# A change to a kernel

A Trainium2 kernel in raw Bass. Each change is traced through the code before it is run; then its result is given, and at the end why.

## The inputs

From the reference program:

~~~python
kernel_name = 'mk_xattn_ffn_d2_seqx_r8_2553f0'
~~~

The reference program's inputs, by name, type and shape:

~~~text
x: float32 [16, 64, 256]
ctx_512: float32 [16, 64, 64]
L0_ffn_router_w: float32 [8, 256]
L0_ffn_gate_w: float32 [8, 512, 256]
L0_ffn_up_w: float32 [8, 512, 256]
L0_ffn_down_w: float32 [8, 256, 512]
L1_xattn_Wq: float32 [2048, 256]
L1_xattn_w_kc_q: float32 [16, 128, 192]
L1_xattn_w_kc_kv: float32 [16, 128, 64]
L1_xattn_W_qr: float32 [16, 192, 64]
L1_xattn_W_kr: float32 [16, 64, 64]
L1_xattn_Wo: float32 [256, 2048]
L1_ffn_weight: float32 [256, 256]
L1_ffn_scale: float32 [256]
L1_ffn_expert_masks: float32 [32, 256, 256]
L1_ffn_router_w: float32 [32, 256]
~~~

## The kernel

This version passes the check below. Parts that the changes do not touch are left out, as marked.

~~~python
from contextlib import ExitStack
import numpy as np
import concourse.bass as bass
from concourse import mybir
F32, F32R, BF16, I32, U32 = mybir.dt.float32, mybir.dt.float32r, mybir.dt.bfloat16, mybir.dt.int32, mybir.dt.uint32
ALU, ACT, AX = mybir.AluOpType, mybir.ActivationFunctionType, mybir.AxisListType
P = 128
NT = 8
H = 256
S = 64
NPAIR = 16
NKV = 8
HD = 8
KVW = 2 * 2 * 4 * S
KV_TILE = KVW + 2 * NKV * 2 * (HD + 1)
EPS = 1e-5
# ... lines 17 to 24 stand in the diff
PACK = 4
B_BITS = 3
NPAIR_D = NE_D + NT - 1
NGROUP = 5
PAY = 2 * H
FIRST_ROWS = 5
NH = 16
NU = NH // 2
KD = 128
QD = 192
NUNIT = 6
F_W = 4 * H + 2 * QD + 2 * S
R_W = 2 * QD + P
FOLD_BANKS = ((7, 0, 1, 3),) + 3 * ((4, 5, 6, 7), (0, 1, 2, 3)) + ((4, 5, 6, 7),)
FOLD_SLOT = (7, 6, 0, 1, 2, 3, 4, 5)
MASKS_EACH = 4
UNITS = [(0, 0), (0, 1), (2, 0), (2, 1), (1, 0), (1, 1)]
SBUF_BASE, SBUF_END = 16512, 229344
C_IOTA, C_ROW, C_TILE, C_KCOS, C_KSIN, C_QCOS = 0, 128, 129, 137, 201, 265
C_W = C_QCOS + 3 * 2 * S
Q_SCALE = float(np.float32(1.0) / np.sqrt(np.float32(HD)))
class Chain:
    def __init__(self, eng, sem):
        self.eng, self.sem, self.base, self.n = eng, sem, 0, 0
    def __call__(self, ins):
        self.n += 1
        ins.then_inc(self.sem, 1)
        self.eng.wait_ge(self.sem, self.base + self.n)
    def enter(self, i, per):
        self.start = self.base + self.n
        self.base, self.n = self.start + i * per, 0
    def leave(self, trips, per):
        assert self.n == per, (self.n, per)
        self.base, self.n = self.start + trips * per, 0
class Routing:
    def __init__(self, sb, s, n_e, n_blk, choices):
# ... lines 61 to 64 left out
        self.top_i = sb(f"top_i{s}", [P, NT, 8], U32)
# ... lines 66 to 76 left out
        self.owner = sb(f"owner{s}", [P, n_blk], U32)
def build(nc, x, ctx_in, cst_in, sel_in, kv_in, router_w, ffn_w, fold_in,
          weight_t, scale, masks_t, router_dt, out):
    with ExitStack() as ctx:
        places = {}
        place = [SBUF_BASE]
        def sb(name, shape, dt=F32):
            n = int(np.prod(shape[1:])) * (2 if dt == BF16 else 4)
            at = place[0]
            place[0] = (at + n + 31) // 32 * 32
            places[name] = at
            return nc.alloc_sbuf_tensor_at(name, shape, dt, offset=at)
# ... lines 89 to 92 left out
        bank = [ctx.enter_context(nc.psum_tensor(f"bank{i}", [P, 512], F32)) for i in range(8)]
# ... lines 94 to 100 left out
        var = sb("var", [P, NT])
        half_bits = sb("half_bits", [P, NT], I32)
        rstd = sb("rstd", [P, NT])
        root_tmp = sb("root_tmp", [P, 2, NT])
        identf = sb("identf", [P, P])
        ones = sb("ones", [P, P])
        ones_b = sb("ones_b", [P, P], BF16)
        before = sb("before", [P, P], BF16)
        row_max = sb("row_max", [P, 4, NT])
        gate = sb("gate", [P, 2, NT])
        slot = sb("slot", [P, NBLK], U32)
        less_mean_q = sb("less_mean_q", [P, NT])
        kvr_place = place[0]
        kvr = sb("kvr", [P, NT, 2, S])
        rot = sb("rot", [P, 2 * NT, S])
        kvr2 = sb("kvr2", [P, 2 * NT, S])
        kvrT = sb("kvrT", [P, NT * P])
        b_place = place[0]
        raw = [sb(f"raw{i}", [P, 3, 4 * H]) for i in range(2)]
        w_sum = [sb(f"w_sum{i}", [P, 3]) for i in range(2)]
        w_sum2 = sb("w_sum2", [P, 3])
        magic = sb("magic", [P, 1])
        less_magic = sb("less_magic", [P, 1])
        w_rec = [sb(f"w_rec{i}", [P, 3]) for i in range(2)]
        w_mean = sb("w_mean", [P, NE, 3])
        W = sb("W", [P, NE, 3, 4 * H], BF16)
        r_raw = sb("r_raw", [NE, H])
        rT = sb("rT", [P, 2, NE])
        RB = Routing(sb, "_b", NE, NBLK, 2)
# ... lines 130 to 137 stand in the diff
        hs = [sb(f"hs{i}", [P, 6]) for i in range(4)]
        slot_part = sb("slot_part", [P, 2, NT, NBLK], BF16)
        slot_of = sb("slot_of", [P, 2, NBLK])
        spare = sb("spare", [P, NBLK])
        slot_f = sb("slot_f", [P, 2, NBLK])
        a_place = place[0]
        qn = [sb(f"qn{i}", [P, H]) for i in range(2)]
        rstd_q = sb("rstd_q", [P, NT])
        kv = sb("kv", [P, NT, KV_TILE])
        negsel = sb("negsel", [96, 4, 512], BF16)
        qT = [sb(f"qT{i}", [P, 2, P]) for i in range(2)]
        mx = sb("mx", [P, 4, 8])
        mx_rest = sb("mx_rest", [P, 32])
        mx_parts = sb("mx_parts", [P, 3, 32], BF16)
        mxT = [sb(f"mxT{i}", [96, P], BF16) for i in range(2)]
        pnat = [sb(f"pnat{i}", [P, 512]) for i in range(4)]
        pT = [sb(f"pT{i}", [P, 512]) for i in range(4)]
        o_sb = sb("o_sb", [P, 512])
        den_rec = sb("den_rec", [P, NPAIR, 2])
        att = sb("att", [P, H])
        raw.append(sb("raw2", [P, 3, 4 * H]))
        assert place[0] <= SBUF_END
        place[0] = a_place
        place[0] = a_place
        xq32 = sb("xq32", [P, NT, H])
        xrow = sb("xrow", [P, NT, XROW], BF16)
        xg = [sb(f"xg{i}", [P, XROW], BF16) for i in range(4)]
        xgT = [sb(f"xgT{i}", [P, H], BF16) for i in range(2)]
        relu = [sb(f"relu{i}", [P, FF]) for i in range(2)]
        hid = [sb(f"hid{i}", [P, FF]) for i in range(4)]
# ... lines 168 to 237 left out
        top_i_d = sb("top_i_d", [P, NT, 8], U32)
# ... lines 239 to 243 left out
        slot_u = sb("slot_u", [P, NT], U32)
        slot_lo = sb("slot_lo", [P, NT], U32)
        slot_block = sb("slot_block", [P, NT], U32)
# ... lines 247 to 252 left out
        pair_bi = sb("pair_bi", [P, 8 * NGROUP // PACK], U32)
# ... lines 254 to 257 left out
        owner_d = sb("owner_d", [P, NT], U32)
        final_at = sb("final_at", [P, NT - 1], U32)
# ... lines 260 to 277 left out
        x_rows = nc.dram_tensor("x_rows", (NT * P, XROW // 2), U32).ap()
# ... lines 279 to 291 left out
        dve_chain, pool_chain = sem("dve_chain"), sem("pool_chain")
# ... lines 293 to 298 left out
        gap_ready, gate_exp, hot_ready, counted = sem("gap_ready"), sem("gate_exp"), sem("hot_ready"), sem("counted")
        spots_ready, owner_summed, owner_ready = sem("spots_ready"), sem("owner_summed"), sem("owner_ready")
        block_e_ready = sem("block_e_ready")
        gathered = [sem(f"gathered{i}") for i in range(4)]
        xg_turned, xgT_ready, block_w_ready, gu_ready, hid_scaled = (sem(n) for n in ("xg_turned", "xgT_ready", "block_w_ready", "gu_ready", "hid_scaled"))
        h_scale_ready, relu_ready = sem("h_scale_ready"), sem("relu_ready")
        hid_done, runs_ready, h_turned, hT_ready, y_ready, y_copied = (sem(n) for n in ("hid_done", "runs_ready", "h_turned", "hT_ready", "y_ready", "y_copied"))
        y_stored = [sem(f"y_stored{i}") for i in range(2)]
        slot_parts_ready, slot_summed, slot_ready = (sem(n) for n in ("slot_parts_ready", "slot_summed", "slot_ready"))
        x2_ready, XNT_split = sem("x2_ready"), sem("XNT_split")
        scales_q_ready, XN_acted = sem("scales_q_ready"), sem("XN_acted")
        kv_rotated, kv_turned, kvrT_ready = sem("kv_rotated"), sem("kv_turned"), sem("kvrT_ready")
        f_loaded = [sem(f"f_loaded{u}") for u in range(NU)]
        A_split, A_copied, A_less, M_copied = sem("A_split"), sem("A_copied"), sem("A_less"), sem("M_copied")
        A_ready, A_done = (sem(n) for n in ("A_ready", "A_done"))
        V_done, M_ready, M_done = (sem(n) for n in ("V_done", "M_ready", "M_done"))
        q_ready, roped_ready, keyed, qrT_ready = (sem(n) for n in ("q_ready", "roped_ready", "keyed", "qrT_ready"))
        s_ready, s_less, s_exp, prob_ready = (sem(n) for n in ("s_ready", "s_less", "s_exp", "prob_ready"))
        prob_turned, probT_ready, c_ready, ctxT_ready = (sem(n) for n in ("prob_turned", "probT_ready", "c_ready", "ctxT_ready"))
        o_ready, x3_ready, pe_waited, first_half = sem("o_ready"), sem("x3_ready"), sem("pe_waited"), sem("first_half")
        d_loaded, wT_ready, WE_ready = (sem(n) for n in ("d_loaded", "wT_ready", "WE_ready"))
        rd_summed, rd_ready, x3_turned, xT_ready = (sem(n) for n in ("rd_summed", "rd_ready", "x3_turned", "xT_ready"))
        l_ready, l_copied, hot_d_ready, counted_d = (sem(n) for n in ("l_ready", "l_copied", "hot_d_ready", "counted_d"))
        scales_ready, l_summed, centred, x_tok_stored = (sem(n) for n in ("scales_ready", "l_summed", "centred", "x_tok_stored"))
        pairs_ready, one_hots_ready, one_hots_summed, owner_d_ready = (
            sem(n) for n in ("pairs_ready", "one_hots_ready", "one_hots_summed", "owner_d_ready"))
        var_ready, root_ready = sem("var_ready"), sem("root_ready")
        sorted_back = [sem(f"sorted_back{b}") for b in range(4, NT)]
        acc_cleared = sem("acc_cleared")
# ... lines 328 to 334 stand in the diff
            y, v, (a, b) = rstd[:, lo:hi], var[:, lo:hi], (root_tmp[:, i, lo:hi] for i in range(2))
            link(dve.tensor_scalar(half_bits[:, lo:hi], v.bitcast(I32), 1, None, ALU.arith_shift_right))
            link(dve.tensor_scalar(y.bitcast(I32), half_bits[:, lo:hi], -1.0, float(0x5F3759DF), ALU.mult, ALU.add))
            for _ in range(3):
                link(dve.tensor_tensor(a, y, y, ALU.mult))
                link(dve.scalar_tensor_tensor(b, a, -0.5, v, ALU.mult, ALU.mult))
                link(dve.scalar_tensor_tensor(y, b, 1.5, y, ALU.add, ALU.mult))
        def positions(dve, link, R, start, nth, B):
            n = R.choices * NT
            link(dve.tensor_tensor(R.base[:], R.base[:], start[:, None, :].to_broadcast([P, NT, R.n_e]), ALU.add))
            for k in range(R.choices):
                link(dve.tensor_tensor(R.picked[:], R.hot[:, k], R.base[:], ALU.mult))
                link(dve.tensor_reduce(R.pos[:, 0, k * NT:(k + 1) * NT], R.picked[:], AX.X, ALU.add))
            pos, lo, blk = (R.pos[:, i, :] for i in range(3))
            link(dve.tensor_copy(R.pos_i[:], pos))
            link(dve.tensor_scalar(R.pos_i[:], R.pos_i[:], 7, None, ALU.arith_shift_right))
            link(dve.tensor_copy(blk, R.pos_i[:]))
            link(dve.scalar_tensor_tensor(lo, blk, -float(P), pos, ALU.mult, ALU.add))
            link(dve.tensor_tensor(R.of_block[:, 0], blk[:, :, None].to_broadcast([P, n, R.n_blk]),
                                   cst[:, None, C_IOTA:C_IOTA + R.n_blk].to_broadcast([P, n, R.n_blk]), ALU.is_equal))
            for k in range(R.choices):
                c = slice(k * NT, (k + 1) * NT)
                dve.tensor_tensor(R.of_block[:, 1, c], R.of_block[:, 0, c],
                                  cst[:, C_TILE:C_TILE + NT, None].to_broadcast([P, NT, R.n_blk]), ALU.mult)
            dve.tensor_scalar(R.of_block[:, 2], R.of_block[:, 0], cst[:, C_ROW:C_ROW + 1], None, ALU.mult)
            dve.tensor_tensor(R.at_row[:], lo[:, :, None].to_broadcast([P, n, P]),
                              cst[:, None, C_IOTA:C_IOTA + P].to_broadcast([P, n, P]), ALU.is_equal).then_inc(spots_ready, 1)
            dve.wait_ge(owner_summed, nth)
            dve.tensor_copy(R.owner[:], B[:, 0:R.n_blk]).then_inc(owner_ready, 1)
# ... lines 364 to 403 left out
        def _(sp):
            def load_x(c):
                sp.dma_start(X[:, 2 * c:2 * c + 2, :], x.rearrange("(t p) d -> p t d", p=P)[:, 2 * c:2 * c + 2, :]).then_inc(rows_in[c], 16)
            def load_kv(t):
                sp.dma_start(kv[:, t, :], kv_in[t]).then_inc(kv_loaded[t % 4], 16)
            def load_expert(e):
                sp.dma_start(raw[e % 3][:].rearrange("p m n -> p (m n)"), ffn_w[e]).then_inc(raw_loaded[e % 3], 16)
            load_x(0)
            load_kv(0)
            sp.dma_start(negsel[:].bitcast(F32).rearrange("p a n -> p (a n)"), sel_in).then_inc(sel_loaded, 16)
            load_expert(0)
            for c in range(1, NT // 2):
                load_x(c)
            load_kv(1)
            load_expert(1)
            load_kv(2)
            load_expert(2)
            sp.dma_start(cst[:], cst_in).then_inc(cst_loaded, 16)
            sp.dma_start(ctx_sb[:].rearrange("p b d -> p (b d)"), ctx_in).then_inc(ctx_loaded, 16)
            sp.dma_start(r_raw[:], router_w).then_inc(r_loaded, 16)
            for e in range(3, NE):
                load_kv(e)
                sp.wait_ge(raw_used, e - 2)
                load_expert(e)
            def load_fold(u):
                sp.dma_start(folds[u][:], fold_in[u]).then_inc(f_loaded[u], 16)
            sp.wait_ge(raw_used, NE)
            load_fold(0)
            load_fold(5)
            sp.wait_ge(xrow_ready, 1)
            sp.dma_start(x_rows.rearrange("(t p) d -> p t d", p=P), xrow[:].bitcast(U32)).then_inc(xrow_stored, 16)
            sp.wait_ge(logits_ready, 1)
            sp.wait_ge(kvrT_ready, 2)
            sp.wait_ge(xrow_stored, 16)
            for n, u in enumerate((1, 2, 3, 4, 6)):
# ... lines 439 to 445 stand in the diff
                    sp.dma_start(yg[:, 2 * c:2 * c + 2, k, :], y_by_tile[:, k, 2 * c:2 * c + 2]).then_inc(rows_in[c], 16)
            sp.wait_ge(M_ready, 1)
            load_fold(NU - 1)
            sp.wait_ge(x2_ready, NT)
            sp.wait_ge(M_ready, 5)
            for dst, src in ((w_raw[:].rearrange("p k o -> p (k o)"), weight_t), (o_scale[:], scale), (rdT[:].rearrange("p k e -> p (k e)"), router_dt)):
                sp.dma_start(dst, src).then_inc(d_loaded, 16)
            for u in range(NU):
                sp.wait_ge(keyed, 2 * u + 4)
                lo = MASKS_EACH * FOLD_SLOT[u]
                hi = lo + MASKS_EACH
                sp.dma_start(WE[:, lo:hi], masks_t[lo:hi].rearrange("e p n -> p e n")).then_inc(f_loaded[u], 16)
            for t in range(NT):
                sp.wait_ge(centred, t + 1)
                sp.dma_start(x_tok[t * P:(t + 1) * P, :], pay[:, t, :]).then_inc(x_tok_stored, 16)
        @block.gpsimd
        def _(pool):
            link = Chain(pool, pool_chain)
            link(pool.memset(identf[:], 0.0))
            pool.affine_select(out=identf[:], in_=identf[:], compare_op=ALU.not_equal, fill=1.0, base=0,
                               pattern=[[-1, P]], channel_multiplier=1).then_inc(consts_built, 1)
            pool.memset(ones[:], 1.0).then_inc(consts_built, 1)
            link(pool.memset(ident[:], 0.0))
            pool.affine_select(out=ident[:], in_=ident[:], compare_op=ALU.not_equal, fill=1.0, base=0,
                               pattern=[[-1, P]], channel_multiplier=1).then_inc(consts_built, 1)
            pool.memset(ones_b[:], 1.0).then_inc(bconsts_built, 1)
            link(pool.memset(before[:], 0.0))
            pool.affine_select(out=before[:], in_=before[:], compare_op=ALU.is_ge, fill=1.0, base=0,
                               pattern=[[-1, P]], channel_multiplier=1).then_inc(bconsts_built, 1)
# ... lines 475 to 491 left out
            for j in range(NBLK + 8):
                if 7 <= j < NBLK + 7:
                    b = j - 7
                    pool.wait_ge(h_scale_ready, b + 1)
                    pool.tensor_scalar(hid[b % 4][:], hid[b % 4][:], hs[b % 4][:, 4:5], MAGIC, ALU.mult, ALU.add).then_inc(hid_scaled, 1)
                if 4 <= j < NBLK:
                    pool.wait_ge(xgT_ready, j - 2)
                    pool.wait_ge(gathered[j % 4], 16 * (j // 4))
                if j < NBLK:
                    pool.indirect_dma_start(out=xg[j % 4][:].bitcast(U32), out_offset=None, in_=x_rows,
                                            in_offset=bass.IndirectOffsetOnAxis(ap=RB.owner[:, j:j + 1], axis=0)).then_inc(gathered[j % 4], 16)
                if j == 8:
                    pool.wait_ge(slot_ready, 1)
                if j >= 8:
                    b = j - 8
                    pool.wait_ge(y_copied, b + 2)
                    pool.indirect_dma_start(out=y_rows, out_offset=bass.IndirectOffsetOnAxis(ap=slot[:, b:b + 1], axis=0),
                                            in_=y[b % 2][:], in_offset=None).then_inc(y_stored[b % 2], 16)
# ... lines 510 to 536 left out
        def _(pe):
# ... lines 538 to 645 left out
                                          XN[:, 2 * h + t, k * P:(k + 1) * P], identf[:])
                mm.then_inc(XN_turned, 1)
            pe.wait_ge(r_ready, 1)
            for t in range(NT):
                pe.wait_ge(XNT_ready, t // 2 + 1)
                for k in range(2):
                    mm = pe.matmul(bank[3][:, 64 + t * NE:64 + (t + 1) * NE], XNT[:, k, t * P:(t + 1) * P], rT[:, k, :],
                                   start=k == 0, stop=k == 1)
            mm.then_inc(logits_ready, 1)
            pe.wait_ge(hot_ready, 1)
            count(pe, RB.hot_b, NE, bank[4], counted)
            sort(pe, RB, bank[5], 1)
            pe.wait_ge(block_e_ready, 1)
            pe.wait_ge(owner_ready, 1)
            pe.sem_inc(h_turned, 2)
            def turn_rows(j, q, r):
                pe.wait_ge(gathered[r], 16 * q + 16)
                pe.wait_ge(xgT_ready, j + 1)
                for k in range(2):
                    mm = pe.transpose(bank[0].bitcast(BF16)[:, k * P:(k + 1) * P], xg[r][:, k * P:(k + 1) * P], ident[:])
                mm.then_inc(xg_turned, 1)
            def expert_of(j):
                return pe.value_load(block_ei[0:1, bass.ds(j, 1)], min_val=0, max_val=NE - 1)
            def run_of(i):
                return pe.value_load(run_e[0:1, bass.ds(i, 1)], min_val=0, max_val=(1 << 3 * RUN) - 1)
            def in_run(word, k):
                return (word >> (3 * k)) & (NE - 1)
            def gate_up(j, par, e):
                pe.wait_ge(xgT_ready, j + 2)
                pe.wait_ge(hid_done, j + 1)
                for k in range(2):
                    for m in range(2):
                        mm = pe.matmul(bank[1 + 2 * m + par][:], xgT[par][:, k * P:(k + 1) * P],
                                       W[:, bass.ds(e, 1), m, k * FF:(k + 1) * FF].rearrange("p a i -> p (a i)"), start=k == 0, stop=k == 1)
                mm.then_inc(gu_ready, 1)
            def turn_hidden(j, r):
                pe.wait_ge(hid_scaled, j + 1)
                for k in range(4):
                    mm = pe.transpose(bank[5][:, k * P:(k + 1) * P], hid[r][:, k * P:(k + 1) * P], identf[:])
                mm.then_inc(h_turned, 1)
            def down(j, par, e):
                pe.wait_ge(hT_ready, j + 2)
                pe.wait_ge(y_copied, j + 1)
                for k in range(4):
                    mm = pe.matmul(bank[6][:, 0:H], hidT[par][:, k * P:(k + 1) * P],
                                   W[:, bass.ds(e, 1), 2, k * H:(k + 1) * H].rearrange("p a o -> p (a o)"), start=k == 0, stop=k == 3)
                mm.then_inc(y_ready, 1)
            def fold_queries(u):
                pe.wait_ge(f_loaded[u], 16)
                for c in range(2):
                    at = bank[FOLD_BANKS[u][c]]
                    if u == 2:
                        pe.wait_ge(*((A_split, 2), (M_done, 1))[c])
                    elif u == 3:
                        pe.wait_ge(A_split, 3 + c)
                    elif u > 3:
                        pe.wait_ge(A_copied, 2 * (u - 4) + c + 1)
                    for h in range(2):
                        mm = pe.matmul(at[:, h * QD:(h + 1) * QD], f_wq[u][:, h, c * P:(c + 1) * P],
                                       f_kcq[u][:, h, :], start=True, stop=True)
                    mm.then_inc(A_ready, 1)
            def fold_values(u):
                at = bank[FOLD_BANKS[u][2]]
                if u >= 3:
                    pe.wait_ge(V_done, u - 1)
                if u == 3:
                    pe.wait_ge(M_done, 2)
                if u > 3:
                    pe.wait_ge(M_copied, 2 * (u - 3))
                for h in range(2):
                    pe.matmul(at[h * S:(h + 1) * S, 0:H], f_kv[u][:, h, :], f_wo[u][:, h, :], start=True, stop=True)
            def fold_keys(u):
                at = (bank[FOLD_BANKS[u][3]][:, 0:2 * P], bank[FOLD_BANKS[u][2]][:, 2 * P:4 * P])
                if u == 1:
                    pe.wait_ge(A_split, 1)
                elif u in (2, 3):
                    pe.wait_ge(M_done, u - 1)
                elif u > 3:
                    pe.wait_ge(M_copied, 2 * (u - 3) - 1)
                for c, (lo, n) in enumerate(((0, 64), (64, 128), (192, 64))):
                    k0 = 2 * QD + (64 if c == 2 else 0)
                    for r in range(2):
                        mm = pe.matmul(at[r][:, lo:lo + n], f_rot[u][r * S:(r + 1) * S, c * P:(c + 1) * P],
                                       f_rot[u][r * S:(r + 1) * S, k0:k0 + n], start=True, stop=True)
                mm.then_inc(M_ready, 1)
            for j in range(4):
                turn_rows(j, 0, j)
# ... lines 733 to 739 stand in the diff
                    e_up, e_down = in_run(word, r + 3), in_run(word, r)
                    turn_hidden(j, r)
# ... lines 742 to 754 stand in the diff
                    pe.wait_ge(hid_done, NBLK + 1)
                    fold_values(0)
            pe.sem_inc(keyed, 2)
            pe.sem_inc(s_ready, 1)
            pe.sem_inc(c_ready, 1)
            pe.wait_ge(y_copied, NBLK + 1)
            fold_keys(0)
            for u in range(1, NU):
                fold_queries(u)
                fold_values(u)
                fold_keys(u)
            def half(h, g):
                return h if g == 0 else 1 - h
            def place_of(h, b):
                return h if b % 2 == 0 else 1 - h
            def settle(mm, n):
                mm.then_inc(first_half, 1)
                pe.wait_ge(first_half, n)
                pe.sem_inc(pe_waited, 1)
            def split_ready(u):
                return (A_split, 2 * u + 2) if u < 2 else (A_less, u - 1)
            def keys_folded(u):
                return (M_done, u + 1) if u < 2 else (M_copied, 2 * (u - 1))
            def project(u, n):
                c, g = UNITS[n]
                if n == 0:
                    pe.wait_ge(*split_ready(u))
                pe.wait_ge(roped_ready, NUNIT * u + n + 1)
                if u == 0 and n == 1:
# ... lines 784 to 987 left out
        def _(act):
# ... lines 989 to 1013 left out
            def outputs(t):
                act.wait_ge(pv_ready, 2 * t + 2)
                if t:
                    act.wait_ge(o_turned, t)
                act.activation(o_sb[:], bank[6][:], ACT.Copy).then_inc(pv_read, 1)
# ... lines 1019 to 1025 left out
            for t in range(NT):
                for kvl in range(4):
                    exp(t, kvl)
                if t:
                    outputs(t - 1)
                over_mean(t)
                unturn_probs(t, 0)
                if t + 2 < NT:
                    queries(t + 2)
                for kvl in range(1, 4):
                    if t + 1 < NT:
                        magnitudes(t + 1, kvl - 1)
                    unturn_probs(t, kvl)
            outputs(NT - 1)
            act.wait_ge(kv_turned, 1)
            for h in range(2):
                act.activation(kvrT[:, h * 512:(h + 1) * 512], bank[h][:], ACT.Copy).then_inc(kvrT_ready, 1)
            act.wait_ge(r_turned, 1)
            act.activation(rT[:].rearrange("p k e -> p (k e)"), bank[3][:, 0:2 * NE], ACT.Copy).then_inc(r_ready, 1)
            for h in range(NT // 2):
                act.wait_ge(XN_turned, h + 1)
                act.activation(XNT[:, :, 2 * h * P:2 * (h + 1) * P], bank[4 + h % 4][:].rearrange("p (k n) -> p k n", k=2),
                               ACT.Copy).then_inc(XNT_ready, 1)
            act.wait_ge(xs_ready, 1)
            for t in range(NT):
                act.activation(xq32[:, t, :], XN[:, t, :], ACT.Identity, scale=row_max[:, 1, t:t + 1], bias=magic[:]).then_inc(xq_ready, 1)
            act.wait_ge(gap_ready, 1)
            act.activation(gate[:, 1, :], gate[:, 0, :], ACT.Exp).then_inc(gate_exp, 1)
            act.sem_inc(xgT_ready, 1)
            act.sem_inc(hT_ready, 1)
            act.sem_inc(y_copied, 1)
            def rows(j, par, r):
                act.wait_ge(xg_turned, j + 1)
                act.activation(hs[r][:, 0:1], xg[r][:, H:H + 2].bitcast(F32), ACT.Copy, scale=block_w[:, 0, bass.ds(j, 1)])
                act.activation(xgT[par][:], bank[0].bitcast(BF16)[:, 0:H], ACT.Copy).then_inc(xgT_ready, 1)
            def relus(j, par):
                act.wait_ge(gu_ready, j + 1)
                act.wait_ge(hid_done, j + 1)
                act.activation(relu[par][:], bank[1 + par][:], ACT.Relu).then_inc(relu_ready, 1)
            def hidden_rows(j, par):
                act.wait_ge(h_turned, j + 3)
                act.activation(hidT[par][:], bank[5][:], ACT.Identity, bias=less_magic[:]).then_inc(hT_ready, 1)
            def outputs(j, h, par, r):
                act.wait_ge(y_ready, j + 1)
                if h:
                    act.wait_ge(y_stored[par], 16 * h)
                act.activation(y[par][:], bank[6][:, 0:H], ACT.Copy, scale=hs[r][:, 5:6]).then_inc(y_copied, 1)
            act.wait_ge(block_w_ready, 1)
            for j in range(4):
# ... lines 1075 to 1091 stand in the diff
            def fold(u):
                banks = [bank[i] for i in FOLD_BANKS[u]]
                for c in range(2):
                    act.wait_ge(A_ready, 2 * u + c + 1)
                    act.activation(AW_hi[u][:, c, :], banks[c][:, 0:2 * QD], ACT.Copy).then_inc(A_done, 1)
                if u >= 2:
                    for c in range(2):
                        act.activation(AW_full[u][:, c, :], banks[c][:, 0:2 * QD], ACT.Copy).then_inc(A_copied, 1)
                act.wait_ge(M_ready, u + 1)
                act.activation(VW[:, u, :], banks[2][:, 0:H], ACT.Copy).then_inc(V_done, 1)
                if u >= 2:
                    for r, keys in enumerate((banks[3][:, 0:2 * P], banks[2][:, 2 * P:4 * P])):
                        act.activation(MW[u][:, r, :], keys, ACT.Copy).then_inc(M_copied, 1)
            def exp(u, h):
                act.wait_ge(s_less, 2 * u + h + 5)
                act.activation(prob[:, :, h, :], prob[:, :, h, :], ACT.Exp).then_inc(s_exp, 1)
            def queries(u):
                for g in range(2):
                    act.wait_ge(keyed, 2 * u + g + 3)
                    act.wait_ge(s_ready, u + 1)
                    act.activation(qrT[:, g * 512:(g + 1) * 512], bank[2 + g][:], ACT.Copy).then_inc(qrT_ready, 1)
            def probs(u):
                for g in range(2):
                    act.wait_ge(prob_turned, 2 * u + g + 1)
                    act.wait_ge(c_ready, u + 1)
                    act.activation(probT[:, g * 512:(g + 1) * 512], bank[6 + g][:], ACT.Copy).then_inc(probT_ready, 1)
            def contexts(u):
                act.wait_ge(c_ready, u + 2)
                for g in range(2):
                    act.activation(ctxT[:, u, g * 512:(g + 1) * 512], bank[6 + g][:], ACT.Copy).then_inc(ctxT_ready, 1)
# ... lines 1122 to 1128 stand in the diff
                act.activation(XN[:, t, :], X[:, t, :], ACT.Identity, scale=rstd[:, t:t + 1], bias=less_mean_q[:, t:t + 1]).then_inc(XN_acted, 1)
            for h in range(NT // 2):
                act.wait_ge(XN_turned, NT // 2 + h + 1)
                act.activation(XNT_hi[:, :, 2 * h * P:2 * (h + 1) * P], bank[h][:].rearrange("p (k n) -> p k n", k=2),
                               ACT.Copy).then_inc(XNT_ready, 1)
            for u in range(NU):
                queries(u)
                if u:
                    probs(u - 1)
                exp(u, 0)
                if u:
                    contexts(u - 1)
                exp(u, 1)
            probs(NU - 1)
            contexts(NU - 1)
            def copy_x3(t):
                act.wait_ge(x3_turned, t + 1)
                if t >= 2:
                    act.wait_ge(l_ready, t - 1)
                act.activation(xT[t % 2][:], bank[4 + t % 2][:, 0:2 * P], ACT.Copy).then_inc(xT_ready, 1)
            def copy_logits(t):
                act.wait_ge(l_ready, t + 1)
                act.activation(l_d[:, t, :], bank[6][:, 0:NE_D], ACT.Copy).then_inc(l_copied, 1)
            for t in range(4):
                copy_x3(t)
                if t >= 1:
                    copy_logits(t - 1)
            copy_logits(3)
            for t in range(4, NT):
# ... lines 1158 to 1189 left out
        def _(dve):
# ... lines 1191 to 1320 left out
            link(dve.tensor_scalar(gate[:, 0, :], gate[:, 1, :], 1.0, None, ALU.add))
            link(dve.reciprocal(gate[:, 0, :], gate[:, 0, :]))
            link(dve.tensor_tensor(gate[:, 1, :], gate[:, 1, :], gate[:, 0, :], ALU.mult))
            dve.wait_ge(counted, 1)
            link(dve.tensor_copy(RB.base[:].rearrange("p t e -> p (t e)"), bank[4][:, 0:NT * NE]))
            link(dve.tensor_scalar(RB.counts_i[:, 0, :], bank[4][:, NT * NE:NT * NE + NE], float(P - 1), None, ALU.add))
            link(dve.tensor_scalar(RB.counts_i[:, 0, :], RB.counts_i[:, 0, :], 7, None, ALU.arith_shift_right))
            n_blocks, upto, start = (RB.counts[:, i, :] for i in range(3))
            link(dve.tensor_copy(n_blocks, RB.counts_i[:, 0, :]))
            link(dve.tensor_tensor_scan(upto, ones[:, 0:NE], n_blocks, 0.0, ALU.mult, ALU.add))
            link(dve.tensor_tensor(start, upto, n_blocks, ALU.subtract))
            link(dve.tensor_scalar(start, start, float(P), None, ALU.mult))
            positions(dve, link, RB, start, 1, bank[5])
            link(dve.tensor_tensor(below[:], upto[:, None, :].to_broadcast([P, NBLK, NE]),
                                   cst[:, C_IOTA:C_IOTA + NBLK, None].to_broadcast([P, NBLK, NE]), ALU.is_le))
            link(dve.tensor_reduce(block_e[:], below[:], AX.X, ALU.add))
            link(dve.tensor_scalar(block_e[:], block_e[:], float(NE - 1), None, ALU.min))
            dve.tensor_copy(block_ei[:], block_e[:]).then_inc(block_e_ready, 1)
            dve.wait_ge(slot_summed, 1)
            dve.tensor_scalar(slot_f[:, 0, :], bank[7][:, 0:NBLK], 0.0, cst[:, C_ROW:C_ROW + 1], ALU.is_ge, ALU.mult)
            link(dve.tensor_tensor(slot_f[:, 1, :], spare[:], bank[7][:, 0:NBLK], ALU.add))
            link(dve.tensor_tensor(slot_f[:, 1, :], slot_f[:, 1, :], slot_f[:, 0, :], ALU.add))
            dve.tensor_tensor(slot[:], slot_f[:, 1, :], bank[5][:, 0:NBLK], ALU.add).then_inc(slot_ready, 1)
            link(dve.tensor_tensor(w_prod[:, 0, :], w_mean[:, :, 0], w_mean[:, :, 0], ALU.mult))
            link(dve.tensor_tensor(w_prod[:, 0, :], w_prod[:, 0, :], w_mean[:, :, 1], ALU.mult))
            link(dve.tensor_scalar(w_prod[:, 1, :], w_mean[:, :, 2], 1.0 / QMAX, None, ALU.mult))
            link(dve.tensor_tensor(below[:], block_e[:, :, None].to_broadcast([P, NBLK, NE]),
                                   cst[:, None, C_IOTA:C_IOTA + NE].to_broadcast([P, NBLK, NE]), ALU.is_equal))
            for k in range(2):
# ... lines 1350 to 1356 stand in the diff
                so_far = run_part[:]
            dve.scalar_tensor_tensor(run_e[:], so_far, float(NE), block_e[:, 0:seventh:4], ALU.mult, ALU.add).then_inc(runs_ready, 1)
            dve.sem_inc(hid_done, 2)
            def hidden(j, r):
                par, h = r % 2, hs[r]
                if not isinstance(j, int) or j >= 4:
                    dve.wait_ge(h_turned, j - 1)
                dve.wait_ge(relu_ready, j + 1)
                link(dve.scalar_tensor_tensor(hid[r][:], bank[1 + par][:], 0.0, relu[par][:], ALU.max, ALU.mult))
                dve.tensor_tensor(hid[r][:], hid[r][:], bank[3 + par][:], ALU.mult).then_inc(hid_done, 1)
                dve.wait_ge(hid_done, j + 3)
                link(dve.tensor_reduce(h[:, 1:2], hid[r][:], AX.X, ALU.max, apply_absolute_value=True))
                link(dve.tensor_scalar(h[:, 2:3], h[:, 1:2], h[:, 0:1], EPS, ALU.mult, ALU.max))
                inverse = dve.reciprocal(h[:, 3:4], h[:, 2:3])
                dve.tensor_scalar(h[:, 5:6], h[:, 2:3], block_w[:, 1, bass.ds(j, 1)], None, ALU.mult)
                link(inverse)
# ... lines 1373 to 1383 stand in the diff
                banks = [bank[i] for i in FOLD_BANKS[u]]
                for c in range(2):
                    dve.wait_ge(A_done, 2 * u + c + 1)
                    dve.tensor_tensor(AW_lo[u][:, c, :], banks[c][:, 0:2 * QD], AW_hi[u][:, c, :].bitcast(F32),
                                      ALU.subtract).then_inc(A_split, 1)
                dve.wait_ge(M_ready, u + 1)
                dve.tensor_copy(MW[u][:, 0, :], banks[3][:, 0:2 * P])
                dve.wait_ge(V_done, u + 1)
                dve.tensor_copy(MW[u][:, 1, :], banks[2][:, 2 * P:4 * P]).then_inc(M_done, 1)
            def split_rest(u):
                dve.wait_ge(A_copied, 2 * (u - 2) + 2)
                dve.tensor_tensor(AW_lo[u][:], AW_full[u][:], AW_hi[u][:].bitcast(F32), ALU.subtract).then_inc(A_less, 1)
            def rope(u, n):
                c, g = UNITS[n]
                dve.wait_ge(q_ready, NUNIT * u + n + 1)
                dve.wait_ge(keyed, 2 * u + 2)
                src = bank[g][:].rearrange("p (b s) -> p b s", s=S)
                for r in range(2):
                    at = C_QCOS + (2 * c + r) * S
                    ins = dve.tensor_tensor(roped[n][:, r, :].rearrange("p (b s) -> p b s", s=S), src,
                                            cst[:, None, at:at + S].to_broadcast([P, 8, S]), ALU.mult)
                ins.then_inc(roped_ready, 1)
            def less_max(u, h):
                dve.wait_ge(s_ready, u + 2)
                if u:
                    dve.wait_ge(prob_turned, 2 * u)
                src = bank[4 + h][:].rearrange("p (t l) -> p t l", l=S)
                link(dve.tensor_reduce(s_stat[:, h, 0, :], src, AX.X, ALU.max))
                dve.tensor_tensor(prob[:, :, h, :], src, s_stat[:, h, 0, :, None].to_broadcast([P, NT, S]), ALU.subtract).then_inc(s_less, 1)
# ... lines 1413 to 1610 left out
    return np.repeat(one, S, axis=1).view(np.float32)
def context_rows(c):
    c = np.asarray(c)
    rows = c.reshape(NT, P, S).transpose(1, 0, 2)
    per_half = np.tile(c.transpose(1, 0, 2), (2, 1, 1))
    return np.concatenate([rows, per_half], axis=1).reshape(P, 3 * NT * S)
# ... lines 1617 to 1640 left out
    both = np.stack([qr, qr[:, :, :, ::-1]], axis=1).reshape(NU, P, 2 * QD)
# ... lines 1642 to 1649 left out
def kernel(**inputs):
# ... lines 1651 to 1654 left out
    inputs["L0_ffn_w"] = expert_weights(*(inputs[f"L0_ffn_{n}_w"] for n in ("gate", "up", "down")))
# ... lines 1656 to 1670 left out
~~~

## The check

Each version is built for the chip and then run in the instruction-level simulator with its race detector on. The run must end, and the outputs must be finite and agree with the reference within bounds. A version can fail by a data race, a semaphore race, a deadlock, NaN or inf, wrong values, a read of memory that it has not written, or a refusal by the build. The simulator fills memory that was never written with NaN and refuses most reads of bytes that still belong to an earlier tile. The race detector takes semaphore waits and drains, with what follows from them, as order. Queue order serves between TensorE's matmuls and transposes, except in the row-tile case below; on another engine it does not order a compute instruction's write after an earlier compute instruction's read, whatever the distance. It also counts as data races, when nothing orders them, two engines on one PSUM bank and 32-partition quadrant, reads included; two matmuls from different row tiles of one tiling mode into one bank and quadrant; and two Pool instructions in which different Q7 cores both read or both write the same 16 partitions, the cores being counted from each operand's start partition. A wait on an engine's compute instruction covers its earlier compute instructions. Most reads of SBUF or PSUM bytes last written under another tensor's name are refused, padding included.

## Change 1, to the kernel above

~~~diff
--- before.py
+++ after.py
@@ -17,8 +17,9 @@
 MAGIC = 1.5 * 2.0 ** 23
 NE = 8
 FF = 512
-NBLK = 24
+NBLK = 23
 RUN = 7
+ROUNDS = (NBLK - RUN) // 4
 XROW = 258
 QMAX = 127.0
 NE_D = 32
@@ -130,8 +131,8 @@
         below = sb("below", [P, NBLK, NE])
         block_e = sb("block_e", [P, NBLK])
         block_ei = sb("block_ei", [P, NBLK], U32)
-        run_part = sb("run_part", [P, NBLK // 4 - 1])
-        run_e = sb("run_e", [P, NBLK // 4 - 1], U32)
+        run_part = sb("run_part", [P, ROUNDS + 1])
+        run_e = sb("run_e", [P, ROUNDS + 1], U32)
         below2 = sb("below2", [P, NBLK, NE])
         block_w = sb("block_w", [P, 2, NBLK])
         w_prod = sb("w_prod", [P, 2, NE])
@@ -328,7 +329,7 @@
         dg_turned, dgT_ready, pT_ready, z_ready, z_added = (sem(n) for n in ("dg_turned", "dgT_ready", "pT_ready", "z_ready", "z_added"))
         block = ctx.enter_context(nc.Block())
         def rows_back(b):
-            return (gathered[b], 16 * (NBLK // 4) + 16) if b < 4 else (sorted_back[b - 4], 16)
+            return (gathered[b], 16 * len(range(b, NBLK, 4)) + 16) if b < 4 else (sorted_back[b - 4], 16)
         def row(a, t):
             return a[:, bass.ds(t, 1), :].rearrange("p a d -> p (a d)")
         def inverse_root(dve, link, lo=0, hi=NT):
@@ -439,7 +440,7 @@
                 sp.wait_ge(xgT_ready, 7 + 3 * n)
                 load_fold(u)
             for par in range(2):
-                sp.wait_ge(y_stored[par], 16 * (NBLK // 2))
+                sp.wait_ge(y_stored[par], 16 * len(range(par, NBLK, 2)))
             y_by_tile = y_rows[0:2 * NT * P].rearrange("(k t p) d -> p k t d", k=2, p=P)
             for c in range(NT // 2):
                 for k in range(2):
@@ -733,7 +734,7 @@
                 if j:
                     gate_up(j - 1, (j - 1) % 2, expert_of(j - 1))
             pe.wait_ge(runs_ready, 1)
-            with pe.Fori(0, NBLK // 4 - 1) as i:
+            with pe.Fori(0, ROUNDS) as i:
                 word = run_of(i)
                 for r in range(4):
                     j = 4 * i + r
@@ -742,13 +743,15 @@
                     turn_rows(j + 4, i + 1, r)
                     gate_up(j + 3, (r + 1) % 2, e_up)
                     down(j, r % 2, e_down)
-            word, last = run_of(NBLK // 4 - 2), expert_of(NBLK - 1)
-            for j in range(NBLK - 4, NBLK):
-                e_down = in_run(word, j - NBLK + 8) if j < NBLK - 1 else last
+            word = run_of(ROUNDS)
+            for k in range(RUN):
+                j = 4 * ROUNDS + k
                 turn_hidden(j, j % 4)
+                if j + 4 < NBLK:
+                    turn_rows(j + 4, ROUNDS + 1 + k // 4, j % 4)
                 if j + 3 < NBLK:
-                    gate_up(j + 3, (j + 1) % 2, last)
-                down(j, j % 2, e_down)
+                    gate_up(j + 3, (j + 3) % 2, in_run(word, k + 3))
+                down(j, j % 2, in_run(word, k))
                 if j == NBLK - 4:
                     fold_queries(0)
                 if j == NBLK - 3:
@@ -1075,17 +1078,12 @@
                 rows(j, j % 2, j)
                 if j:
                     relus(j - 1, (j - 1) % 2)
-            for i in range(NBLK // 4 - 1):
-                for r in range(4):
-                    j = 4 * i + r
-                    hidden_rows(j, r % 2)
-                    rows(j + 4, r % 2, r)
-                    relus(j + 3, (r + 1) % 2)
-                    outputs(j, 2 * i + r // 2, r % 2, r)
-            for j in range(NBLK - 4, NBLK):
+            for j in range(NBLK):
                 hidden_rows(j, j % 2)
+                if j + 4 < NBLK:
+                    rows(j + 4, j % 2, j % 4)
                 if j + 3 < NBLK:
-                    relus(j + 3, (j + 1) % 2)
+                    relus(j + 3, (j + 3) % 2)
                 outputs(j, j // 2, j % 2, j % 4)
             act.sem_inc(qrT_ready, 2)
             act.sem_inc(ctxT_ready, 2)
@@ -1122,7 +1120,7 @@
             for u in range(NU):
                 if u == NU - 2:
                     for par in range(2):
-                        act.wait_ge(y_stored[par], 16 * (NBLK // 2))
+                        act.wait_ge(y_stored[par], 16 * len(range(par, NBLK, 2)))
                 fold(u)
             act.wait_ge(scales_q_ready, 1)
             for t in range(NT // 2, NT):
@@ -1350,7 +1348,7 @@
                 link(dve.tensor_tensor(below2[:], below[:], w_prod[:, k:k + 1, :].to_broadcast([P, NBLK, NE]), ALU.mult))
                 link(dve.tensor_reduce(block_w[:, k, :], below2[:], AX.X, ALU.add))
             dve.sem_inc(block_w_ready, 1)
-            seventh = 4 * (NBLK // 4 - 2) + 1
+            seventh = 4 * ROUNDS + 1
             so_far = block_e[:, RUN - 1:RUN - 1 + seventh:4]
             for k in range(RUN - 2, 0, -1):
                 link(dve.scalar_tensor_tensor(run_part[:], so_far, float(NE), block_e[:, k:k + seventh:4], ALU.mult, ALU.add))
@@ -1373,11 +1371,13 @@
                 dve.tensor_scalar(h[:, 4:5], h[:, 3:4], h[:, 0:1], QMAX, ALU.mult, ALU.mult).then_inc(h_scale_ready, 1)
             for j in range(4):
                 hidden(j, j)
-            with dve.Fori(1, NBLK // 4) as i:
+            with dve.Fori(1, ROUNDS + 1) as i:
                 link.enter(i - 1, 16)
                 for r in range(4):
                     hidden(4 * i + r, r)
-                link.leave(NBLK // 4 - 1, 16)
+                link.leave(ROUNDS, 16)
+            for j in range(4 * ROUNDS + 4, NBLK):
+                hidden(j, j % 4)
             dve.sem_inc(roped_ready, 2)
             dve.sem_inc(s_less, 4)
             def fold(u):
~~~

### Trace

1. Hunks in order.
- Constants: NBLK 24 to 23, and ROUNDS = (23-7)//4 = 4.
- `run_part`, `run_e`: width ROUNDS+1 = 5 (was 24//4-1 = 5).
- `rows_back`: target on `gathered[b]`.
- SP: targets on `y_stored[par]`.
- PE: Fori trip count 5 to 4, and a tail of 7 blocks using `turn_hidden`, `turn_rows`, `gate_up`, `down` (banks 0 to 6, `xg`, `xgT`, `hid`, `hidT`); the fold inserts at NBLK-4 and NBLK-3 keep their form.
- ACT: one unrolled loop over `hidden_rows`, `rows`, `relus`, `outputs`.
- ACT fold: `y_stored` target.
- DVE: `seventh` = 17.
- DVE: Fori(1,5), then a static tail for 20..22, with `link.leave(4, 16)`.

2. Is 23 blocks enough? Two choices of 1024 tokens give 2048 rows over 8 experts. The rounded-up block count is at most (2048 + 8*127)/128 = 23.9, so 23. Capacity holds for any routing.

3. Packed words. `block_e[:, 6:6+17:4]` takes 6, 10, 14, 18, 22, which is five entries with the last index 22 < 23. For k = 5..1, `block_e[:, k:k+17:4]` also gives five, and k = 0 likewise. Word i holds blocks 4i..4i+6. Seven 3-bit fields stay below 2^21, exact in fp32. Word 4 covers 16..22. `in_run(word, k+3)` is used for k <= 3, so field 6 at most. Experts are right.

4. PE loop by hand. Trip i=0: r=0 turns hidden 0, rows 4 (q=1), gate_up 3, down 0. Trip i=3, r=3: j=15, rows 19, gate_up 18, down 15. Tail k=0: j=16, rows 20 with q=5, so `gathered[0]` >= 96. Pool issues blocks 0, 4, ..., 20 on `gathered[0]`, six DMAs, 96. k=2: rows 22, `gathered[2]` >= 96, blocks 2..22 are six. k=3: no rows, gate_up 22 with parity 0, down 19. Fold inserts apart, k=4..6 have only hidden and down. The sequence is complete.

5. Store and gather totals. `len(range(0,23,2))` = 12 and for parity 1 it is 11; Pool scatters b = 0..22, giving 12 and 11. `rows_back`: 6, 6, 6, 5 gathers plus one. `gathered[3]` gets blocks 3..19, five, so target 96. These agree; the later Pool gathers themselves are left out.

6. ACT order: j=18 does hidden_rows 18, rows 22, relus 21, outputs 18. j=19 does hidden_rows 19, relus 22, outputs 19. j=20..22 do hidden_rows and outputs. `outputs(22)` waits `y_stored[0]` >= 16*11, which scatters 0..20 supply. No cycle shows here.

7. DVE: `hidden` has four `link` calls, so 16 per trip matches `leave(4, 16)`. The Fori covers 4..19, then 20, 21, 22 run with integer j. `hidden(22)` waits `h_turned` >= 21; the counter starts at 2, so blocks 0..18 turned are enough. It also waits `relu_ready` >= 23, given by relus(22). Counts close.

8. Fold inserts in the PE tail. `fold_queries(0)` now follows down(19). FOLD_BANKS[0] is (7, 0, 1, 3), so it writes banks 7 and 0. Can ACT still be reading bank 0? The last writer is turn_rows(22), and rows(22) reads it. gate_up(22), issued just before in k=3, waits `xgT_ready` >= 24, which is 1 + 23 increments. Bank 0 is free. Bank 7 was read by DVE for `slot` before the block work.

9. `fold_values(0)` follows down(20), behind `pe.wait_ge(hid_done, NBLK + 1)`. It writes `bank[FOLD_BANKS[0][2]]`, bank 1, columns 0:H, both partition halves. Who reads bank 1 last? `gate_up(j, par, e)` writes `bank[1 + 2 * m + par]`, so parity 0 owns banks 1 and 3 and parity 1 owns banks 2 and 4. With NBLK = 24 the last block, 23, was odd and sat in banks 2 and 4; bank 1 last held block 22, and the wait for 25 = 2 + 23 meant blocks 0..22 were done. With NBLK = 23 the last block is 22, even, in banks 1 and 3. The wait is for 24 = 2 + 22, so only blocks 0..21 are done.

10. Does another wait order `hidden(22)` before this write? Its read is `scalar_tensor_tensor(hid[r][:], bank[1 + par][:], 0.0, relu[par][:], ...)` on DVE, par = 0, so bank 1. Before fold_values(0), PE has waited on `hid_scaled` >= 21 (block 20), `hT_ready` >= 22 (hidden_rows 20) and `y_copied` >= 21 (block 19). ACT's relus(22) precedes hidden_rows(20) on its queue, so the ACT read of bank 1 is covered by the `hT_ready` wait. The DVE read is not: the newest DVE event PE knows is the `hid_done` of block 21, and hidden(22) comes after that. `hidden(22)` in turn waits for nothing that PE does after the fold. `fold_values(0)` with u = 0 takes none of its inner waits.

11. So a TensorE write into bank 1 and a VectorE read of bank 1 have no order either way, on the same quadrants and on columns 0..255 in common. The Trainium skill's PSUM page says such accesses must be guarded by bank and quadrant, and that hardware raises a collision. On an unlucky schedule the gate product of block 22 is also overwritten.

12. Remaining place: `fold_keys(0)` writes banks 3 and 1 after `y_copied` >= 24, which is 1 + 23 outputs, so every hidden is done. That one is ordered. `turn_hidden` on bank 5 and down on bank 6 keep their waits.

13. Weighing: counts, packing and capacity all hold, and no deadlock appears. The parity change of the last block leaves the wait before `fold_values(0)` one `hid_done` short for bank 1. The missing order exists on every schedule, whereas wrong values would need particular timing. The forecast is a data race on PSUM bank 1 between the PE fold matmul and DVE's `hidden(22)`.

Verdict before the run: it fails with a data race (chance of passing: 4 in 100).

### Result

The version failed with a data race.

~~~text
PsumBankConflict: PSUM bank conflict (core 0): PE WRITE(bank1) and the earlier DVE READ(bank1) both use PSUM bank 1, partitions 0-31, and nothing orders them: the earlier instruction is DVE instruction #481 and engine PE is only synchronized with DVE instructions through #475.
Prior Instruction I-7585 : DVE TensorScalarPtr wait:S[relu_ready]>=23 out=[dt.float32@hid2_151_set:[[512, 128], [1, 512]]] in=[dt.float32@bank1_set:[[512, 128], [1, 512]], 0, dt.float32@relu0_147_set:[[512, 128], [1, 512]]] op0=AluOpType.max reverse0=False op1=AluOpType.mult reverse1=False apply_transpose=False is_tensor_scalar_addr=False is_scalar_tensor_tensor=True is_tensor_tensor_scan=False negate_second_output=False  update:S[dve_chain]++1
Current Instruction I-2594 :  PE Matmult wait:S[hid_done]>=24 out=[dt.float32@bank1_set:[[512, 64], [1, 256]]] in=[dt.float32@fold0_201_set+896:[[2048, 128], [1, 256]], dt.float32@fold0_201_set+1408:[[2048, 128], [1, 64]]] start_tensor_calc=True stop_tensor_calc=True tile_size=(128, 64) tile_position=(0, 0) 
~~~

## Trying a fix

Steps 9 to 11 found this: I-2594, the `fold_values(0)` matmul, waits `hid_done` >= 24, while I-7585, the `hid2` product of block 22, still reads bank 1. With `dve.sem_inc(hid_done, 2)`, all 23 blocks make 25, so that wait needs `NBLK + 2`.

~~~diff
--- before.py
+++ after.py
@@ -756,5 +756,5 @@
                     fold_queries(0)
                 if j == NBLK - 3:
-                    pe.wait_ge(hid_done, NBLK + 1)
+                    pe.wait_ge(hid_done, NBLK + 2)
                     fold_values(0)
             pe.sem_inc(keyed, 2)
~~~

At 25 every `hidden` has finished its reads of banks 1 and 3, and relus(22) comes before hidden(22) through `relu_ready`. The stronger wait cannot deadlock: gate_up(22) and the turn of block 18 were issued before it, and nothing that hidden(22) needs follows it on PE. `fold_keys(0)` already waits for all 23 outputs. The remaining risk is a later fault in left-out lines that this stop hid. Chance of passing: 89 in 100.

The patched version passed the check.

The pass confirms that the order before `fold_values(0)` was the fault; the patched version was not run on a chip. The raised count cures the race without moving work. It also makes that fold wait for block 22's second product, whose only PSUM read is of bank 3, and the PE work queued behind it waits too. Placing the fold after `turn_hidden(22)`, whose `hid_scaled` wait covers the same reads, would be another place; this was not run.

## Why change 1 failed

The rule that decides is in the check's text and the Trainium skill's PSUM page: two engines on one PSUM bank and 32-partition quadrant need an order. Before the change the same wait also stopped one block short, but parity protected the lines: the uncovered block 23 was odd and sat in banks 2 and 4. On a chip, when the timings meet, the page reports `PSUM_COLLISION` and wrong read data.

The trace in hindsight. The forecast was right. Step 9 decided it, by setting the wait beside the even parity of block 22, and step 10 ruled out the other PE waits while showing that `relus(22)` is covered. The pass of the patched version supports the counts of steps 2 to 7 for the simulated inputs. Step 5 left the later Pool gathers open because their lines are not printed; nothing in the verdict rested on them.

To carry over. When a block count changes parity in a double-buffered PSUM loop, recompute which banks the last block occupies. Then check that each later access to those banks by another engine, in the same quadrants, is ordered after the last block's accesses, whichever wait gives that order.
